# Two-image residual convolution encoder and decoder with group-normalised input

A Trainium2 kernel in raw Bass, and a series of changes to it. Each change is traced through the code, then its result is given.

The sync engine loads two images in three row groups each and streams sixteen weight arrays through the four slots of `raw`; the scalar engine scales them into `w_sb`, rounding those kept in two parts to a high part, and for these the vector engine forms the low part. For each image the vector engine takes `bn_stats`, the tensor engine multiplies them by `same_channel` so that the four pixel quadrants' statistics lie side by side in PSUM, and `bn_aggr` gives the moments that normalise the image into `flat0`. The convolutions are then cut into `PIECES`, each of them before the transposed ones accumulated in bank `piece.index % BANKS` and read from there by the vector engine, which rectifies those without a residual; at level 0 those without a residual are split further by the scalar and gpsimd engines, those with one by the scalar and vector engines. Level 1 works on high and low parts, level 2 on plain fp32, and two transposed convolutions produce `result`, which five DMAs store, four of them issued by the sync engine. Each engine runs its own program, and all order between engines comes from counted semaphores.

## The inputs

The reference program's inputs, by name, type and shape:

~~~text
x: float32 [2, 32, 64, 64]
L0_conv_e0b0c1: float32 [32, 32, 3, 3]
L0_conv_e0b0c2: float32 [32, 32, 3, 3]
L0_conv_e0b1c1: float32 [32, 32, 3, 3]
L0_conv_e0b1c2: float32 [32, 32, 3, 3]
L0_conv_e1b0c1: float32 [32, 32, 3, 3]
L0_conv_e1b0c2: float32 [32, 32, 3, 3]
L0_conv_e1b0ds: float32 [32, 32, 1, 1]
L0_conv_e1b1c1: float32 [32, 32, 3, 3]
L0_conv_e1b1c2: float32 [32, 32, 3, 3]
L0_conv_e2b0c1: float32 [32, 32, 3, 3]
L0_conv_e2b0c2: float32 [32, 32, 3, 3]
L0_conv_e2b0ds: float32 [32, 32, 1, 1]
L0_conv_e2b1c1: float32 [32, 32, 3, 3]
L0_conv_e2b1c2: float32 [32, 32, 3, 3]
L0_conv_dec0w: float32 [32, 32, 2, 2]
L0_conv_dec1w: float32 [32, 32, 2, 2]
~~~

## The kernel

This version passes the check below. Parts that the changes do not touch are left out, as marked.

~~~python
from contextlib import ExitStack
from concourse import mybir
F32 = mybir.dt.float32
F32R = mybir.dt.float32r
BF16 = mybir.dt.bfloat16
ACT = mybir.ActivationFunctionType
ALU = mybir.AluOpType
IMAGES, CH, SIDE = 2, 32, 64
P = 4 * CH
BLOCKS = [SIDE // 2, SIDE // 4, SIDE // 8]
ODD_ROWS = [b + 1 for b in BLOCKS]
ODD_COLS = [b + 1 for b in BLOCKS]
FLAT_PITCH = BLOCKS[0] + 1
FLAT = (BLOCKS[0] + 2) * FLAT_PITCH + 2
ODD0_PITCH = BLOCKS[0] + 1
PITCH = [b + 1 for b in BLOCKS]
MAP = [(b + 2) * (b + 1) + 2 for b in BLOCKS]
RUN = [(b + 1) * (b + 1) + 1 for b in BLOCKS]
EVEN_RUN = [b * (b + 1) for b in BLOCKS]
EARLY_RUN = 8 * PITCH[1]
BN_SCALE = float(1.0 / (1.0 + 0.001) ** 0.5)
GN_EPS = 1e-5
BANK = 512
BANKS = 8
STATS = 6
STATS_ROWS = [(0, 10), (10, 12), (22, 10)]
VALUES = STATS * len(STATS_ROWS)
NORM_ROWS = [(0, 12), (12, 20)]
LOW_ROWS = [(12, 11), (23, 9)]
WARM_UP = [22, 14]
FILL = 2
EARLY = 3
DEC0_BANKS = [4, 5, 6, 7]
BY_ACT = {3, 7}
STORES = [(0, 1), (1, 1), (3, 2), (5, 3)]
STORED_BY_ACT = 2
RAW_SLOTS = 4
RELU_SLOTS = 4
WEIGHTS = [
    ("e0b0c1", 4, 1.0), ("e0b0c2", 4, BN_SCALE ** 2), ("e0b1c1", 4, BN_SCALE), ("e0b1c2", 4, BN_SCALE),
    ("e1b0c1", 7, BN_SCALE), ("e1b0c2", 4, BN_SCALE), ("e1b0ds", 1, BN_SCALE),
    ("e1b1c1", 4, BN_SCALE), ("e1b1c2", 4, BN_SCALE),
    ("e2b0c1", 7, BN_SCALE), ("e2b0c2", 4, BN_SCALE), ("e2b0ds", 1, BN_SCALE),
    ("e2b1c1", 4, BN_SCALE), ("e2b1c2", 4, BN_SCALE),
    ("dec0w", 4, BN_SCALE), ("dec1w", 4, BN_SCALE ** 3),
]
STAGE_NAMES = [w[0] for w in WEIGHTS if not w[0].endswith("ds")]
STAGE = {name: s for s, name in enumerate(STAGE_NAMES)}
W_INDEX = {name: k for k, (name, _, _) in enumerate(WEIGHTS)}
def in_parts(k):
    return not WEIGHTS[k][0].startswith("e2") and WEIGHTS[k][0] != "dec0w"
WHOLE = [(1, 1), (1, 2), (2, 1), (2, 2), (0, 0)]
SIDES = [(0, 0, 2 * CH, 2 * CH, (0, 1)), (0, 2 * CH, 2 * CH, 2 * CH, (0, 2)),
         (1, 0, CH, CH, (1, 0)), (1, CH, 3 * CH, CH, (1, 0)),
         (1, 2 * CH, CH, CH, (2, 0)), (1, 3 * CH, 3 * CH, CH, (2, 0))]
SIDES_BY_ACT = {(1, 0): 2, (1, 1): 2, (2, 0): 3, (2, 1): 2}
class Stage:
    def __init__(self, name, kind, level, rows, residual=None, shortcut=None):
        self.name, self.kind, self.level, self.rows = name, kind, level, rows
        self.residual, self.shortcut = residual, shortcut
        self.together = level == 2 or kind in ("dec0", "dec1")
        self.direct = level > 0
        self.from_bank = self.direct and kind == "even"
        self.whole = name == "e1b1c2" or level == 2
        if kind in ("dec0", "dec1"):
            self.total = 2 if kind == "dec0" else 8
            return
        self.total = ODD_ROWS[level] if kind in ("odd", "down") else BLOCKS[level]
STAGES = [
    Stage("e0b0c1", "odd", 0, 11),
    Stage("e0b0c2", "even", 0, 16, residual="normed"),
    Stage("e0b1c1", "odd", 0, 11),
    Stage("e0b1c2", "even", 0, 16, residual="block0"),
    Stage("e1b0c1", "down", 1, 17),
    Stage("e1b0c2", "even", 1, 16, shortcut="e1b0ds"),
    Stage("e1b1c1", "odd", 1, 17),
    Stage("e1b1c2", "even", 1, 16, shortcut="identity"),
    Stage("e2b0c1", "down", 2, 9),
    Stage("e2b0c2", "even", 2, 8, shortcut="e2b0ds"),
    Stage("e2b1c1", "odd", 2, 9),
    Stage("e2b1c2", "even", 2, 8, shortcut="identity"),
    Stage("dec0w", "dec0", 1, 1),
    Stage("dec1w", "dec1", 0, 1),
]
RELU_WIDTH = STAGES[0].rows * ODD_COLS[0] + 1
class Piece:
    def __init__(self, stage, index, images, row, rows):
        self.stage, self.index, self.images, self.row, self.rows = stage, index, images, row, rows
def cut_pieces():
    pieces = []
    for s, stage in enumerate(STAGES):
        for images in [range(IMAGES)] if stage.together else [range(i, i + 1) for i in range(IMAGES)]:
            for row in range(0, stage.total, stage.rows):
                pieces.append(Piece(s, len(pieces), images, row, min(stage.rows, stage.total - row)))
    return pieces
PIECES = cut_pieces()
def last_piece(stage, images, last_row):
    return max(p.index for p in PIECES if p.stage == stage and p.images[0] <= images[-1]
               and images[0] <= p.images[-1] and p.row <= last_row)
def last_row_read(piece):
    stage = STAGES[piece.stage]
# ... lines 102 to 109 left out
def build(nc, x, consts, weights, out):
    ctx = ExitStack()
    with ctx:
        def sb(name, shape, dt=F32):
            return ctx.enter_context(nc.sbuf_tensor(name, shape, dt))
        def sem(name):
            return ctx.enter_context(nc.semaphore(name))
        x_sb = sb("x_sb", [P, IMAGES, 32, 32])
        normed = sb("normed", [P, IMAGES, 32, 32])
        block0 = sb("block0", [P, IMAGES, 32, 32])
        skip0 = sb("skip0", [P, 8, IMAGES, 2, 8, 8])
        skip1 = sb("skip1", [P, 2, 2, 2, IMAGES, 8, 8], F32R)
        result = sb("result", [P, 8, IMAGES * 2 * 64])
        split0 = sb("split0", [P, 2, IMAGES, 2, 2, MAP[1]], F32R)
        planes2 = sb("planes2", [P, IMAGES, 2, 2, MAP[2]])
        odd0 = sb("odd0", [P, 2, IMAGES, ODD_ROWS[0], ODD0_PITCH], F32R)
        flat1 = odd0[:].rearrange("p h i r c -> p (h i r c)")[:, 0:2 * IMAGES * MAP[1]].rearrange(
            "p (h i n) -> p h i n", h=2, i=IMAGES)
        flat2 = sb("flat2", [P, IMAGES, MAP[2]])
        odd2 = sb("odd2", [P, IMAGES, RUN[2]])
        corner2 = sb("corner2", [P, IMAGES, EVEN_RUN[2]])
        sides2 = sb("sides2", [P, 2, IMAGES, RUN[2]])
        last2 = sb("last2", [P, IMAGES, EVEN_RUN[2]])
        odd1_size, corner1_size = 2 * IMAGES * RUN[1], 2 * IMAGES * EVEN_RUN[1]
        shared = sb("shared", [P, 3 * odd1_size + corner1_size], F32R)
        flat0 = shared[:, 0:2 * IMAGES * FLAT].rearrange("p (h i n) -> p h i n", h=2, i=IMAGES)
        sides_1 = shared[:, 0:4 * IMAGES * RUN[1]].rearrange("p (s h i n) -> p s h i n", s=2, h=2, i=IMAGES)
        odd1 = shared[:, 2 * odd1_size:3 * odd1_size].rearrange("p (h i n) -> p h i n", h=2, i=IMAGES)
        corner1 = shared[:, 3 * odd1_size:3 * odd1_size + corner1_size].rearrange(
            "p (h i n) -> p h i n", h=2, i=IMAGES)
        odd = [odd0[:, :, :, :, 0:ODD_COLS[0]], odd1]
        up = shared[:, 3 * odd1_size:3 * odd1_size + 4 * 256].rearrange("p (h q n) -> p h q n", h=2, q=2)
        inside = [sb("inside0", [P, 1, ODD_ROWS[0] * PITCH[0]])] + \
            [sb(f"inside{v}", [P, v, RUN[v]]) for v in (1, 2)]
        zeros = sb("zeros", [P, BANK // 2], BF16)
        relu = sb("relu", [P, RELU_SLOTS, RELU_WIDTH])
        raw = sb("raw", [P, RAW_SLOTS, max(m for _, m, _ in WEIGHTS), P])
        w_sb = [sb(f"w_{n}", [P, 2, m, P], F32R) if in_parts(k) else sb(f"w_{n}", [P, 1, m, P])
                for k, (n, m, _) in enumerate(WEIGHTS)]
        same_channel = sb("same_channel", [P, P])
        quad_mask = sb("quad_mask", [P, 4])[:]
        eye_r = sb("eye_r", [P, P], F32R)
        stats = sb("stats", [P, IMAGES, VALUES])
        moments = sb("moments", [P, IMAGES, 2])
        eps4 = sb("eps4", [P, 2])
        scratch = sb("scratch", [P, IMAGES, 8])
        psum = ctx.enter_context(nc.psum_tensor("psum", [P, BANKS, BANK], F32))
        const_loaded = sem("const_loaded")
        eye_loaded = sem("eye_loaded")
        x_loaded = [[sem(f"x_loaded{i}_{h}") for h in range(len(STATS_ROWS))] for i in range(IMAGES)]
        w_loaded = [sem(f"w_loaded_{n}") for n, _, _ in WEIGHTS]
        zeros_set = sem("zeros_set")
        eye_ready = sem("eye_ready")
        ground_set = sem("ground_set")
        norm_step = sem("norm_step")
        stats_spread = sem("stats_spread")
        stats_summed = sem("stats_summed")
        moments_ready = sem("moments_ready")
        deviation = sem("deviation")
        scale_ready = sem("scale_ready")
        norm_ready = sem("norm_ready")
        norm_hi_first = sem("norm_hi_first")
        norm_hi = sem("norm_hi")
        norm_lo_first = sem("norm_lo_first")
        norm_lo = sem("norm_lo")
        w_hi = sem("w_hi")
        w_lo_first = sem("w_lo_first")
        w_lo = sem("w_lo")
        summed = sem("summed")
        relu_ready = sem("relu_ready")
        hi_ready = sem("hi_ready")
# ... lines 181 to 202 left out
        def wait_w_lo(engine, k):
            if k == 0:
                engine.wait_ge(w_lo_first, 1)
            else:
                engine.wait_ge(w_lo, sum(in_parts(j) for j in range(1, k + 1)))
        def wait_raw_free(engine, k):
            if in_parts(k):
                wait_w_lo(engine, k)
            else:
                engine.wait_ge(w_hi, k + 1)
        def lines_of(run, level):
            return run.rearrange("p (r c) -> p r c", c=PITCH[level])[:, :, 0:BLOCKS[level]]
        def flat_inside(half, images, row, rows):
            start = (row + 1) * FLAT_PITCH + 1
            lines = flat0[:, half, images[0], start:start + rows * FLAT_PITCH]
            return lines.rearrange("p (r c) -> p r c", c=FLAT_PITCH)[:, :, 0:BLOCKS[0]]
        def plane1_inside(half, image, i, j, row=0, rows=BLOCKS[1]):
            first = (row + 1) * PITCH[1] + 1
            return lines_of(split0[:, half, image, i, j, first:first + rows * PITCH[1]], 1)
        def planes1_inside(half, image, i, row=0, rows=BLOCKS[1]):
            first = (row + 1) * PITCH[1] + 1
            lines = split0[:, half, image, i, :, first:first + rows * PITCH[1]]
            return lines.rearrange("p j (r c) -> p j r c", c=PITCH[1])[:, :, :, 0:BLOCKS[1]]
        def planes2_inside(image, i):
            first = PITCH[2] + 1
            lines = planes2[:, image, i, :, first:first + EVEN_RUN[2]]
            return lines.rearrange("p j (r c) -> p j r c", c=PITCH[2])[:, :, :, 0:BLOCKS[2]]
        def map1_inside(half, image):
            first = PITCH[1] + 1
            return lines_of(flat1[:, half, image, first:first + EVEN_RUN[1]], 1)
        def maps2_inside():
            first = PITCH[2] + 1
            lines = flat2[:, :, first:first + EVEN_RUN[2]]
            return lines.rearrange("p i (r c) -> p i r c", c=PITCH[2])[:, :, :, 0:BLOCKS[2]]
# ... lines 237 to 245 left out
        def wait_half(engine, index, half):
            signal = made_by(PIECES[index], half)
            engine.wait_ge(signal, sum(made_by(p, half) is signal for p in PIECES[:index + 1]))
        def wait_relu(engine, index):
            stage = STAGES[PIECES[index].stage]
            if stage.from_bank or stage.whole:
                wait_half(engine, index, 1)
            else:
                engine.wait_ge(relu_ready, sum(not (STAGES[p.stage].from_bank or STAGES[p.stage].whole)
                                               for p in PIECES[:index + 1]))
        def bank_of(piece):
            return psum[:, piece.index % BANKS, :]
        def run_of(piece):
            stage = STAGES[piece.stage]
            if stage.level == 0:
                return piece.rows * ODD_COLS[0] if stage.kind == "odd" else piece.rows * BLOCKS[0]
            return (EVEN_RUN if stage.kind == "even" else RUN)[stage.level]
        def sums_of(piece):
            run = run_of(piece)
            if STAGES[piece.stage].level == 2:
                return bank_of(piece)[:, 0:IMAGES * run].rearrange("p (i n) -> p i n", i=IMAGES)
            return bank_of(piece)[:, 0:run]
        def relu_of(piece):
            run = run_of(piece)
            flat_relu = relu[:, piece.index % RELU_SLOTS, 0:len(piece.images) * run]
            return flat_relu.rearrange("p (i n) -> p i n", i=IMAGES) if len(piece.images) > 1 else flat_relu
        def rows_0(run, piece):
            return run.rearrange("p (r c) -> p r c", r=piece.rows)
        def fp32_of(piece):
            if STAGES[piece.stage].residual is not None:
                return block0[:, piece.images[0], piece.row:piece.row + piece.rows, :]
            return relu_of(piece) if STAGES[piece.stage].level else rows_0(relu_of(piece), piece)
        def split_of(piece, half):
            stage = STAGES[piece.stage]
            if stage.level == 0:
                if stage.kind == "odd":
                    return odd[0][:, half, piece.images[0], piece.row:piece.row + piece.rows, :]
                return flat_inside(half, piece.images, piece.row, piece.rows)
            return odd[1][:, half, piece.images[0]]
        def dec0_sums(row):
            return psum[:, DEC0_BANKS[2 * row]:DEC0_BANKS[2 * row] + 2, 0:128]
        def up_half(half, row):
            return up[:, half, row].rearrange("p (j n) -> p j n", j=2)
        def last_bank(n):
            return psum[:, n, 0:256]
        def skip0_of(n):
            return skip0[:, n].rearrange("p i j a b -> p (i j a b)")
        def side_copy(level, image, copy, run=None):
            side, to, start, count, (sy, sx) = copy
            run = (0, RUN[level]) if run is None else run
            first = sy // 2 * PITCH[level] + sx // 2
            if level == 2:
                return sides2[to:to + count, side, image], planes2[start:start + count, image, sy % 2, sx % 2,
                                                                   first:first + RUN[2]]
            source = split0[start:start + count, :, image, sy % 2, sx % 2, first + run[0]:first + run[1]]
            return sides_1[to:to + count, side, :, image, run[0]:run[1]], source.bitcast(F32)
        def corner_copy(level, image, q):
            first = PITCH[level] + 1
            if level == 2:
                return corner2[CH * q:CH * q + CH, image], planes2[0:CH, image, q // 2, q % 2,
                                                                   first:first + EVEN_RUN[2]]
            source = split0[0:CH, :, image, q // 2, q % 2, first:first + EVEN_RUN[1]]
            return corner1[CH * q:CH * q + CH, :, image], source.bitcast(F32)
        def skip1_source(i, j):
            first = PITCH[2] + 1
            lines = planes2[:, :, i, j, first:first + EVEN_RUN[2]]
            return lines.rearrange("p i (r c) -> p i r c", c=PITCH[2])[:, :, :, 0:BLOCKS[2]]
        def source_of_level(level, image):
            return last_piece(STAGE["e0b1c2" if level == 1 else "e1b1c2"], [image], BLOCKS[level - 1] - 1)
        LEVEL0 = [p for p in PIECES if STAGES[p.stage].level == 0 and STAGES[p.stage].kind != "dec1"]
        LAST = [p for p in PIECES if STAGES[p.stage].kind == "dec1"]
        LEVEL2 = {STAGES[p.stage].name: p for p in PIECES if STAGES[p.stage].level == 2}
        DEC0 = [p for p in PIECES if STAGES[p.stage].kind == "dec0"]
        spare = result[:].rearrange("p n c -> p (n c)")
        eye = spare[:, 4 * P:5 * P]
        spread = spare[:, 5 * P:5 * P + IMAGES * 4 * VALUES].rearrange("p (i q s) -> p i q s", i=IMAGES, q=4)
        block = ctx.enter_context(nc.Block())
        @block.sync
        def _(sp):
            def load_x(image):
                for n, (row, rows) in enumerate(STATS_ROWS):
                    sp.dma_start(x_sb[:, image, row:row + rows, :],
                                 x[:, image, row:row + rows, :]).then_inc(x_loaded[image][n], 16)
            load_x(0)
            sp.dma_start(same_channel[:], consts[:, 0:P]).then_inc(const_loaded, 16)
            for k, (name, products, _) in enumerate(WEIGHTS):
                if k >= RAW_SLOTS:
                    wait_raw_free(sp, k - RAW_SLOTS)
                sp.dma_start(raw[:, k % RAW_SLOTS, 0:products, :], weights[k][:]).then_inc(w_loaded[k], 16)
                if k == 0:
                    load_x(1)
                if k == 1:
                    sp.dma_start(eye, consts[:, P + 4:]).then_inc(eye_loaded, 16)
            for first, count in STORES:
                done = range(first + count)
                sp.wait_ge(result_ready, len([n for n in done if n not in BY_ACT]))
                if any(n in BY_ACT for n in done):
                    sp.wait_ge(result_added, len([n for n in done if n in BY_ACT]))
                sp.dma_start(out[:, first:first + count], result[:, first:first + count]).then_inc(stored, 16)
            sp.wait_ge(stored, 16 * (len(STORES) + 1))
        @block.gpsimd
        def _(pool):
            first = FLAT_PITCH + 1
            every = flat0.bitcast(F32).rearrange("p h i n -> p (h i) n")
            pool.memset(every[:, :, 0:first], 0.0)
            pool.memset(every[:, :, BLOCKS[0] * FLAT_PITCH + first - 1:], 0.0)
            pool.memset(every[:, :, first - 1 + FLAT_PITCH:BLOCKS[0] * FLAT_PITCH + 1:FLAT_PITCH],
                        0.0).then_inc(zeros_set, 1)
            def ground(lines, level):
                pitch, end = PITCH[level], (BLOCKS[level] + 1) * PITCH[level]
                pool.memset(lines[:, :, 0:pitch + 1], 0.0)
                pool.memset(lines[:, :, end:], 0.0)
                pool.memset(lines[:, :, 2 * pitch:end:pitch], 0.0).then_inc(zeros_set, 1)
            ground(split0[:].bitcast(F32).rearrange("p h i a b n -> p (h i a b) n"), 1)
            ground(planes2[:].rearrange("p i a b n -> p (i a b) n"), 2)
            ground(flat2[:], 2)
            for image in range(IMAGES):
                pool.wait_ge(norm_ready, 2 * image + 2)
                pool.wait_ge(norm_hi, image + 1)
                for row, rows in LOW_ROWS:
                    pool.tensor_tensor(flat_inside(1, [image], row, rows), normed[:, image, row:row + rows, :],
                                       flat_inside(0, [image], row, rows).bitcast(F32),
                                       ALU.subtract).then_inc(norm_lo, 1)
            for piece in LEVEL0:
                if STAGES[piece.stage].residual is None:
                    wait_half(pool, piece.index, 0)
                    pool.tensor_tensor(split_of(piece, 1), fp32_of(piece), split_of(piece, 0).bitcast(F32),
                                       ALU.subtract).then_inc(lo_ready, 1)
            pool.wait_ge(summed, last_piece(STAGE["e0b1c2"], range(IMAGES), BLOCKS[0] - 1) + 1)
            ground(flat1.bitcast(F32).rearrange("p h i n -> p (h i) n"), 1)
            wait_half(pool, last_piece(STAGE["e1b0c1"], range(IMAGES), 0), 1)
            for image in range(IMAGES):
                pool.wait_ge(skip0_scaled, image + 1)
                pool.tensor_tensor(normed[:, image], normed[:, image], x_sb[:, image], ALU.add).then_inc(skip0_added, 1)
            for i in range(2):
                pool.wait_ge(skip1_hi, i + 1)
                for j in range(2):
                    last = pool.tensor_tensor(skip1[:, 1, i, j], skip1_source(i, j), skip1[:, 0, i, j].bitcast(F32),
                                              ALU.subtract)
                last.then_inc(skip1_ready, 1)
            for count, n in enumerate(sorted(BY_ACT)):
                pool.wait_ge(skip0_ready, IMAGES)
                pool.wait_ge(result_relu, count + 1)
                pool.tensor_tensor(result[:, n], result[:, n], skip0_of(n), ALU.add).then_inc(result_added, 1)
        @block.scalar
        def _(act):
            def weights_hi(k):
                _, products, scale = WEIGHTS[k]
                act.wait_ge(w_loaded[k], 16)
                act.activation(w_sb[k][:, 0], raw[:, k % RAW_SLOTS, 0:products, :], ACT.Copy,
                               scale=scale).then_inc(w_hi, 1)
            def gather_corners(level, image, quadrants=range(4)):
                for q in quadrants:
                    last = act.activation(*corner_copy(level, image, q), ACT.Copy)
                if quadrants[-1] == 3:
                    last.then_inc(corner_ready, 1)
            def gather_sides(level, image):
                wait_half(act, source_of_level(level, image), 1)
                for copy in SIDES[:SIDES_BY_ACT[level, image]]:
                    target, source = side_copy(level, image, copy)
                    last = act.activation(target, source, ACT.Copy)
                last.then_inc(sides_by_act, 1)
            act.wait_ge(ground_set, 1)
            act.activation(scratch[:, 0, 7:8], eps4[:, 0:1], ACT.Sqrt)
            for image in range(IMAGES):
                act.wait_ge(moments_ready, image + 1)
                act.activation(scratch[:, image, 0:1], moments[:, image, 1:2], ACT.Sqrt,
                               bias=eps4[:, 0:1], scale=4.0).then_inc(deviation, 1)
# ... lines 414 to 438 left out
            def scale_skip0(image):
                act.activation(normed[:, image], block0[:, image], ACT.Relu, scale=BN_SCALE).then_inc(skip0_scaled, 1)
# ... lines 441 to 478 left out
        def _(dve):
            steps = [0]
            def step(instruction):
                steps[0] += 1
                instruction.then_inc(norm_step, 1)
                dve.wait_ge(norm_step, steps[0])
            def weights_lo(k):
                _, products, scale = WEIGHTS[k]
                dve.wait_ge(w_hi, k + 1)
                dve.scalar_tensor_tensor(out=w_sb[k][:, 1], in0=raw[:, k % RAW_SLOTS, 0:products, :], scalar=scale,
                                         in1=w_sb[k][:, 0].bitcast(F32), op0=ALU.mult,
                                         op1=ALU.subtract).then_inc(w_lo, 1)
            def add_stats(image):
                for n, (row, rows) in enumerate(STATS_ROWS):
                    dve.wait_ge(x_loaded[image][n], 16)
                    last = dve.bn_stats(stats[:, image, STATS * n:STATS * (n + 1)], x_sb[:, image, row:row + rows, :])
                step(last)
                dve.tensor_tensor(spread[:, image], stats[:, image].unsqueeze(1).to_broadcast([P, 4, VALUES]),
                                  quad_mask.unsqueeze(2).to_broadcast([P, 4, VALUES]),
                                  ALU.mult).then_inc(stats_spread, 1)
            def norm_rows(image, part):
                row, rows = NORM_ROWS[part]
                dve.tensor_scalar(normed[:, image, row:row + rows, :], x_sb[:, image, row:row + rows, :],
                                  moments[:, image, 0:1], scratch[:, image, 5:6], ALU.subtract,
                                  ALU.mult).then_inc(norm_ready, 1)
            def norm(image):
                dve.wait_ge(stats_summed, image + 1)
                dve.bn_aggr(moments[:, image], psum[:, BANKS - 1, 0:4 * VALUES]).then_inc(moments_ready, 1)
                mean, s = moments[:, image, 0:1], scratch[:, image]
                dve.wait_ge(moments_ready, image + 1)
                step(dve.tensor_scalar(s[:, 1:2], moments[:, image, 1:2], 4.0, 4.0 * GN_EPS, ALU.mult, ALU.add))
                dve.reciprocal(s[:, 3:4], s[:, 1:2]).then_inc(norm_step, 1)
                steps[0] += 1
                dve.wait_ge(deviation, image + 1)
                step(dve.reciprocal(s[:, 2:3], s[:, 0:1]))
                step(dve.scalar_tensor_tensor(out=s[:, 5:6], in0=s[:, 3:4], scalar=s[:, 0:1], in1=s[:, 2:3],
                                              op0=ALU.mult, op1=ALU.add))
                if image == 0:
                    dve.wait_ge(zeros_set, 1)
                row, rows = NORM_ROWS[0]
                dve.tensor_scalar(flat_inside(0, [image], row, rows), x_sb[:, image, row:row + rows, :], mean,
                                  s[:, 5:6], ALU.subtract, ALU.mult).then_inc(norm_hi_first, 1)
                dve.tensor_scalar(s[:, 6:7], s[:, 5:6], mean, -1.0, ALU.mult, ALU.mult).then_inc(scale_ready, 1)
                if image == 0:
                    dve.wait_ge(w_hi, 1)
                    dve.tensor_tensor(w_sb[0][:, 1], raw[:, 0, 0:4, :], w_sb[0][:, 0].bitcast(F32),
                                      ALU.subtract).then_inc(w_lo_first, 1)
            def norm_lo_rows(image):
                row, rows = NORM_ROWS[0]
                norm_rows(image, 0)
                dve.wait_ge(norm_ready, image * len(NORM_ROWS) + 1)
                dve.wait_ge(norm_hi_first, image + 1)
                dve.tensor_tensor(flat_inside(1, [image], row, rows), normed[:, image, row:row + rows, :],
                                  flat_inside(0, [image], row, rows).bitcast(F32),
                                  ALU.subtract).then_inc(norm_lo_first, 1)
                norm_rows(image, 1)
            dve.memset(zeros[:], 0.0)
            dve.memset(quad_mask, 0.0)
            dve.memset(eps4[:], 4.0 * GN_EPS).then_inc(ground_set, 1)
            def masks(levels):
                for v in levels:
                    last = dve.memset(inside[v][:], 1.0)
                step(last)
                for v in levels:
                    b = BLOCKS[v]
                    for m in range(IMAGES if v == 2 else 1):
                        mask = inside[v][:, m, 0:PITCH[v] ** 2].rearrange("p (r c) -> p r c", c=PITCH[v])
                        dve.memset(mask[0:64, 0, 0:b + 1], 0.0)
                        dve.memset(mask[64:128, b, 0:b + 1], 0.0)
                        if v > 0:
                            dve.memset(inside[v][:, m, RUN[v] - 1:], 0.0)
                        for i in range(2):
                            dve.memset(mask[64 * i:64 * i + 32, 1 - i:b + 1 - i, 0:1], 0.0)
                            last = dve.memset(mask[64 * i + 32:64 * i + 64, 1 - i:b + 1 - i, b:b + 1], 0.0)
                step(last)
            def side_copies(level, image, first, count):
                for copy in SIDES[first:first + count]:
                    last = dve.tensor_copy(*side_copy(level, image, copy))
                if first + count == len(SIDES):
                    last.then_inc(sides_by_dve, 1)
            def side_rests():
                first = SIDES_BY_ACT[1, 1]
                for copy in SIDES[first:-1]:
                    dve.tensor_copy(*side_copy(1, 1, copy))
                dve.tensor_copy(*side_copy(1, 1, SIDES[-1], (EARLY_RUN, RUN[1]))).then_inc(sides_by_dve, 1)
            masks([0])
            for q in range(4):
                last = dve.memset(quad_mask[CH * q:CH * q + CH, q:q + 1], 1.0)
            step(last)
            add_stats(0)
            norm(0)
            add_stats(1)
            norm_lo_rows(0)
            norm(1)
            norm_lo_rows(1)
            for piece in PIECES[:DEC0[0].index]:
                stage = STAGES[piece.stage]
                image, rows = piece.images[0], slice(piece.row, piece.row + piece.rows)
                dve.wait_ge(summed, piece.index + 1)
                sums = sums_of(piece)
                if stage.residual is None and not stage.from_bank and piece.index >= RELU_SLOTS:
                    before = PIECES[piece.index - RELU_SLOTS]
                    wait_half(dve, before.index, 1)
                if stage.level == 0:
# ... lines 583 to 585 left out
                elif stage.kind != "even":
                    mask = inside[stage.level][:] if stage.level == 2 else inside[1][:, 0]
                if stage.name == "e1b1c2":
                    pairs = sums.rearrange("p (r a c) -> p a r c", a=2, c=PITCH[1])
                    for i in range(2):
# ... lines 591 to 594 left out
                elif stage.name == "e2b0c2":
                    every = sums.rearrange("p i (r c) -> p i r c", c=PITCH[2])[:, :, :, 0:BLOCKS[2]]
                    dve.tensor_scalar(maps2_inside(), every, 0.0, None, ALU.max).then_inc(map_ready, 1)
                elif stage.name == "e2b1c2":
                    dve.tensor_scalar(last2[:], sums, 0.0, None, ALU.max).then_inc(map_ready, 1)
                elif stage.whole:
                    dve.scalar_tensor_tensor(out=odd2[:], in0=sums, scalar=0.0, in1=mask, op0=ALU.max,
                                             op1=ALU.mult).then_inc(map_ready, 1)
                elif stage.from_bank:
                    hi, lo = [map1_inside(half, image) for half in range(2)]
                    dve.tensor_scalar(hi, lines_of(sums, 1), 0.0, None, ALU.max).then_inc(hi_direct, 1)
                    wait_half(dve, piece.index, 0)
                    dve.scalar_tensor_tensor(out=lo, in0=lines_of(sums, 1), scalar=0.0, in1=hi.bitcast(F32),
                                             op0=ALU.max, op1=ALU.subtract).then_inc(lo_direct, 1)
                for target, signal in [] if stage.from_bank or stage.whole else \
                        ([(split_of(piece, 0), hi_direct)] if stage.direct else []) + [(fp32_of(piece), relu_ready)]:
                    if stage.kind in ("odd", "down"):
                        last = dve.scalar_tensor_tensor(out=target, in0=sums, scalar=0.0, in1=mask,
                                                        op0=ALU.max, op1=ALU.mult)
                    elif stage.residual == "normed":
                        dve.wait_ge(norm_ready, 2 * image + 2)
# ... lines 616 to 619 left out
                    last.then_inc(signal, 1)
                if 0 < piece.index < len(WEIGHTS) and in_parts(piece.index):
                    weights_lo(piece.index)
                if piece is LEVEL0[7]:
                    masks([1, 2])
                if piece is LEVEL0[-2]:
                    wait_half(dve, LEVEL0[-3].index, 1)
                    side_copies(1, 0, 2, 2)
                if stage.direct and not stage.from_bank and not stage.whole:
                    wait_relu(dve, piece.index)
                    wait_half(dve, piece.index, 0)
# ... lines 631 to 648 left out
                if piece is LEVEL0[-1]:
                    wait_half(dve, piece.index, 1)
                    side_rests()
                elif piece.index in (source_of_level(level, image) for level in (1, 2)) and piece is not LEVEL0[-3]:
                    wait_half(dve, piece.index, 1)
                    first = SIDES_BY_ACT[stage.level + 1, image]
                    side_copies(stage.level + 1, image, first, len(SIDES) - first)
                    if stage.level == 1 and image == 1:
                        for q in range(3):
                            last = dve.tensor_copy(*corner_copy(2, 1, q))
# ... lines 659 to 672 left out
        def _(pe):
            def products(target, terms, first=True, final=True, skip=False):
                for n, (w, moving) in enumerate(terms):
                    last = pe.matmul(target, w, moving, start=(first and n == 0),
                                     stop=(final and n == len(terms) - 1), skip_group_check=skip)
                return last
            def wait_source(piece, half):
                last = last_row_read(piece)
                if piece.stage == 0:
                    second = last >= NORM_ROWS[1][0]
                    pe.wait_ge(norm_lo_first if half else norm_hi_first, piece.images[0] + 1)
                    if second and half:
                        pe.wait_ge(norm_lo, 2 * piece.images[0] + (1 if last < sum(LOW_ROWS[0]) else 2))
                    elif second:
                        pe.wait_ge(norm_hi, piece.images[0] + 1)
                else:
                    wait_half(pe, last_piece(piece.stage - 1, piece.images, last), half)
            def sum_stats(image):
                pe.wait_ge(stats_spread, image + 1)
                pe.wait_ge(const_loaded, 16)
                pe.matmul(psum[:, BANKS - 1, 0:4 * VALUES], same_channel[:, 0:P],
                          spread[:, image].rearrange("p q s -> p (q s)"),
                          start=True, stop=True).then_inc(stats_summed, 1)
            def warm_up(count, bank=BANKS - 2):
                for _ in range(count):
                    pe.matmul(psum[:, bank, 0:256], zeros[:, 0:P], zeros[:, 0:256], start=True, stop=True)
            def dec1_round(row, part, moving, first=False, final=False):
                w = w_sb[W_INDEX["dec1w"]]
                for q in range(4):
                    lines = slice(CH * q, CH * q + CH)
                    last = pe.matmul(last_bank(4 * row + q), w[lines, part, q],
                                     moving[lines, row].rearrange("p (j i n) -> p i j n", j=2, i=IMAGES),
                                     start=first, stop=final, skip_group_check=True)
                return last
            skip_flat = skip1[:].rearrange("p h r j i a b -> p h r (j i a b)")
            skip_rounds = [(0, 0), (1, 0), (0, 1)]
            def skip_round(row, n):
                part, half = skip_rounds[n]
                dec1_round(row, part, skip_flat[:, half], first=(n == 0))
            pe.wait_ge(ground_set, 1)
            warm_up(WARM_UP[0])
            sum_stats(0)
            warm_up(WARM_UP[1])
            pe.wait_ge(zeros_set, 1)
            for piece in [p for p in PIECES[:DEC0[0].index] if STAGES[p.stage].level < 2]:
# ... lines 718 to 720 left out
                images, level = piece.images, stage.level
                if piece.index >= BANKS:
                    wait_relu(pe, piece.index - BANKS)
                if piece.stage == STAGE["e1b0c1"]:
                    pe.wait_ge(zeros_set, 4)
# ... lines 726 to 728 left out
                flat_columns = piece.rows * FLAT_PITCH + piece.rows * FLAT_PITCH % 2
                if stage.kind == "odd" and level == 0:
                    target = bank_of(piece)[:, 0:flat_columns]
                elif level == 0:
# ... lines 733 to 739 left out
                elif stage.shortcut is not None:
# ... lines 741 to 743 left out
                    terms = [(ds[:, 0, 0], hi), (ds[:, 1, 0], hi), (ds[:, 0, 0], lo)]
                shortcut_last = stage.shortcut is not None and stage.shortcut != "identity"
                started = len(terms) > 0 and not shortcut_last
                if started:
                    products(target, terms, final=False)
                shifts = 3 if stage.kind == "down" else 2
                def moving(half, s):
                    sy, sx = s // shifts, s % shifts
                    if stage.kind == "down":
                        first = sy // 2 * PITCH[1] + sx // 2
                        return split0[:, half, images[0], sy % 2, sx % 2, first:first + RUN[1]]
                    if stage.kind == "odd" and level == 0:
                        first = (piece.row + sy) * FLAT_PITCH + sx
                        return flat0[:, half, images[0], first:first + flat_columns]
# ... lines 758 to 805 left out
            def sums_2(name):
                piece = LEVEL2[name]
                wait_relu(pe, piece.index - BANKS)
                return sums_of(piece)
            def shifted(maps, s, run):
                first = s // 2 * PITCH[2] + s % 2
                return maps[:, :, first:first + run]
            def even_2(name, target, first):
                k = W_INDEX[name]
                pe.wait_ge(w_hi, k + 1)
                wait_half(pe, LEVEL2[name].index - 1, 0)
                products(target, [(w_sb[k][:, 0, s], shifted(odd2, s, EVEN_RUN[2])) for s in range(4)],
                         first=first).then_inc(summed, 1)
# ... lines 819 to 833 left out
            products(target, [(w[:, 0, len(WHOLE) + side], sides2[:, side]) for side in range(2)], first=False,
                     skip=True).then_inc(summed, 1)
            target = sums_2("e2b0c2")
            pe.wait_ge(w_hi, W_INDEX["e2b0ds"] + 1)
            pe.wait_ge(corner_by_dve, 1)
            pe.wait_ge(corner_ready, 2 * IMAGES)
            products(target, [(w_sb[W_INDEX["e2b0ds"]][:, 0, 0], corner2[:])], final=False)
            wait_relu(pe, LEVEL2["e2b0c2"].index + 1 - BANKS)
            warm_up(1, (LEVEL2["e2b0c2"].index + 1) % BANKS)
            even_2("e2b0c2", target, first=False)
            target = sums_2("e2b1c1")
            wait_relu(pe, last_piece(STAGE["e1b1c2"], range(IMAGES), 0))
            pe.wait_ge(skip1_ready, 1)
            wait_w_lo(pe, W_INDEX["dec1w"])
# ... lines 848 to 859 left out
            def dec0_quadrant(q):
                of_q = slice(CH * q, CH * q + CH)
                return pe.matmul(psum[:, DEC0_BANKS[q], 0:128], w[of_q, 0, q], lines[of_q], start=True, stop=True)
# ... lines 863 to 873 left out
            pe.wait_ge(up_lo, 1)
            dec1_round(0, 0, up[:, 1], final=True).then_inc(last_summed, 1)
            pe.wait_ge(up_lo, 2)
            pe.wait_ge(skip1_ready, 2)
# ... lines 878 to 881 left out
            dec1_round(1, 1, up[:, 0])
            dec1_round(1, 0, up[:, 1], final=True).then_inc(last_summed, 1)
def blocks_of(image_map):
    n, c, h, w = image_map.shape
    return image_map.reshape(n, c, h // 2, 2, w // 2, 2).transpose(3, 5, 1, 0, 2, 4).reshape(4 * c, n, h // 2, w // 2)
# ... lines 887 to 897 left out
def pack_sides(packed):
    import numpy as np
    whole = [packed[:, 3 * sy + sx] for sy, sx in WHOLE]
    pairs = np.zeros((P, 2, P), packed.dtype)
    for side, to, start, count, (sy, sx) in SIDES:
        pairs[to:to + count, side] = packed[start:start + count, 3 * sy + sx]
    return np.concatenate([np.stack(whole, 1), pairs], 1)
def shortcut_blocks(w):
    import numpy as np
    packed = np.zeros((4, w.shape[1], 1, 4, w.shape[0]), w.dtype)
    for q in range(4):
        packed[q, :, 0, q, :] = w[:, :, 0, 0].T
    return packed.reshape(4 * w.shape[1], 1, 4 * w.shape[0])
def deconv_blocks(w):
    import numpy as np
    packed = np.zeros((4, w.shape[0], 4, 4 * w.shape[1]), w.dtype)
    for q in range(4):
        packed[q, :, q, :] = w.transpose(0, 2, 3, 1).reshape(w.shape[0], -1)
    return packed.reshape(4 * w.shape[0], 4, 4 * w.shape[1])
def kernel(**inputs):
# ... lines 918 to 939 left out
    ap = {n: nc.dram_tensor(n, a.shape, F32, kind="ExternalInput").ap() for n, a in arrays.items()}
    out = nc.dram_tensor("out", (P, 8, IMAGES * 2 * 64), F32, kind="ExternalOutput").ap()
# ... lines 942 to 946 left out
~~~

## The check

Each version is built for the chip and then run in the instruction-level simulator with its race detector on. The run must end, and the outputs must be finite and agree with the reference within bounds. A version can fail by a data race (a PSUM bank conflict among them), a semaphore race, a deadlock, NaN or inf, wrong values, a read of memory that it has not written, or a refusal by the build. The simulator fills memory that was never written with NaN and refuses most reads of bytes that still belong to an earlier tile.

## Change 1, to the kernel above

~~~diff
--- before.py
+++ after.py
@@ -27,7 +27,8 @@
 VALUES = STATS * len(STATS_ROWS)
 NORM_ROWS = [(0, 12), (12, 20)]
 LOW_ROWS = [(12, 11), (23, 9)]
-WARM_UP = [22, 14]
+WARM_UP = [18, 14]
+STATS_BANKS = [4, 5, 6, 7]
 FILL = 2
 EARLY = 3
 DEC0_BANKS = [4, 5, 6, 7]
@@ -147,7 +148,6 @@
         w_sb = [sb(f"w_{n}", [P, 2, m, P], F32R) if in_parts(k) else sb(f"w_{n}", [P, 1, m, P])
                 for k, (n, m, _) in enumerate(WEIGHTS)]
         same_channel = sb("same_channel", [P, P])
-        quad_mask = sb("quad_mask", [P, 4])[:]
         eye_r = sb("eye_r", [P, P], F32R)
         stats = sb("stats", [P, IMAGES, VALUES])
         moments = sb("moments", [P, IMAGES, 2])
@@ -162,7 +162,7 @@
         eye_ready = sem("eye_ready")
         ground_set = sem("ground_set")
         norm_step = sem("norm_step")
-        stats_spread = sem("stats_spread")
+        stats_ready = sem("stats_ready")
         stats_summed = sem("stats_summed")
         moments_ready = sem("moments_ready")
         deviation = sem("deviation")
@@ -318,7 +318,6 @@
         DEC0 = [p for p in PIECES if STAGES[p.stage].kind == "dec0"]
         spare = result[:].rearrange("p n c -> p (n c)")
         eye = spare[:, 4 * P:5 * P]
-        spread = spare[:, 5 * P:5 * P + IMAGES * 4 * VALUES].rearrange("p (i q s) -> p i q s", i=IMAGES, q=4)
         block = ctx.enter_context(nc.Block())
         @block.sync
         def _(sp):
@@ -492,10 +491,7 @@
                 for n, (row, rows) in enumerate(STATS_ROWS):
                     dve.wait_ge(x_loaded[image][n], 16)
                     last = dve.bn_stats(stats[:, image, STATS * n:STATS * (n + 1)], x_sb[:, image, row:row + rows, :])
-                step(last)
-                dve.tensor_tensor(spread[:, image], stats[:, image].unsqueeze(1).to_broadcast([P, 4, VALUES]),
-                                  quad_mask.unsqueeze(2).to_broadcast([P, 4, VALUES]),
-                                  ALU.mult).then_inc(stats_spread, 1)
+                last.then_inc(stats_ready, 1)
             def norm_rows(image, part):
                 row, rows = NORM_ROWS[part]
                 dve.tensor_scalar(normed[:, image, row:row + rows, :], x_sb[:, image, row:row + rows, :],
@@ -503,7 +499,7 @@
                                   ALU.mult).then_inc(norm_ready, 1)
             def norm(image):
                 dve.wait_ge(stats_summed, image + 1)
-                dve.bn_aggr(moments[:, image], psum[:, BANKS - 1, 0:4 * VALUES]).then_inc(moments_ready, 1)
+                dve.bn_aggr(moments[:, image], psum[:, STATS_BANKS[0]:STATS_BANKS[3] + 1, 0:VALUES]).then_inc(moments_ready, 1)
                 mean, s = moments[:, image, 0:1], scratch[:, image]
                 dve.wait_ge(moments_ready, image + 1)
                 step(dve.tensor_scalar(s[:, 1:2], moments[:, image, 1:2], 4.0, 4.0 * GN_EPS, ALU.mult, ALU.add))
@@ -533,7 +529,6 @@
                                   ALU.subtract).then_inc(norm_lo_first, 1)
                 norm_rows(image, 1)
             dve.memset(zeros[:], 0.0)
-            dve.memset(quad_mask, 0.0)
             dve.memset(eps4[:], 4.0 * GN_EPS).then_inc(ground_set, 1)
             def masks(levels):
                 for v in levels:
@@ -562,9 +557,6 @@
                     dve.tensor_copy(*side_copy(1, 1, copy))
                 dve.tensor_copy(*side_copy(1, 1, SIDES[-1], (EARLY_RUN, RUN[1]))).then_inc(sides_by_dve, 1)
             masks([0])
-            for q in range(4):
-                last = dve.memset(quad_mask[CH * q:CH * q + CH, q:q + 1], 1.0)
-            step(last)
             add_stats(0)
             norm(0)
             add_stats(1)
@@ -688,12 +680,14 @@
                 else:
                     wait_half(pe, last_piece(piece.stage - 1, piece.images, last), half)
             def sum_stats(image):
-                pe.wait_ge(stats_spread, image + 1)
+                pe.wait_ge(stats_ready, image + 1)
                 pe.wait_ge(const_loaded, 16)
-                pe.matmul(psum[:, BANKS - 1, 0:4 * VALUES], same_channel[:, 0:P],
-                          spread[:, image].rearrange("p q s -> p (q s)"),
-                          start=True, stop=True).then_inc(stats_summed, 1)
-            def warm_up(count, bank=BANKS - 2):
+                for q in range(4):
+                    of_q = slice(CH * q, CH * q + CH)
+                    last = pe.matmul(psum[:, STATS_BANKS[q], 0:VALUES], same_channel[of_q, 0:P], stats[of_q, image],
+                                     start=True, stop=True)
+                last.then_inc(stats_summed, 1)
+            def warm_up(count, bank=STATS_BANKS[0] - 1):
                 for _ in range(count):
                     pe.matmul(psum[:, bank, 0:256], zeros[:, 0:P], zeros[:, 0:256], start=True, stop=True)
             def dec1_round(row, part, moving, first=False, final=False):
~~~

The masked `spread` copy and its single statistics matmul are replaced by four 32-partition matmuls into the banks of `STATS_BANKS`, which `bn_aggr` reads together; the warm-up bank and count change. Two things are to be checked: whether banks 4 to 7 keep the sums of `sum_stats` until `bn_aggr` has read them, and whether `stats_ready` covers all three `bn_stats` writes of an image.

`sum_stats` writes `psum[:, STATS_BANKS[q], 0:VALUES]` for four q, so banks 4 to 7 get 18 columns each, and `bn_aggr` reads exactly those 4 x 18 values. The Trainium skill's page "PSUM — Partial Sum Buffer" has matmuls complete in program order, so the `stats_summed` increment on the fourth covers all four.

The default warm-up bank is `STATS_BANKS[0] - 1`, which is 3, and image 0's three pieces of the first stage use banks 0 to 2. Pieces 3 to 5 belong to image 1, for which `wait_source` asks `norm_hi_first` to reach 2; `norm(1)` raises it after waiting for its own `moments_ready`. A `sum_stats(1)` waits for `stats_ready` at 2, raised after `norm(0)` waited for `moments_ready` at 1. Pieces 6 and 7, in banks 6 and 7, follow these on the tensor engine. Both reads therefore finish before their banks are rewritten.

The three `bn_stats` write columns 0:6, 6:12 and 12:18, each after its own `x_loaded` wait. `last.then_inc(stats_ready, 1)` sits on the third. VectorE's queue is strict FIFO and the increment fires on completion, so all 18 columns are covered.

Verdict: it passes the check.

Result: the version passed the check.

## Change 2, to the kernel above

~~~diff
--- before.py
+++ after.py
@@ -533,7 +533,6 @@
                                   ALU.subtract).then_inc(norm_lo_first, 1)
                 norm_rows(image, 1)
             dve.memset(zeros[:], 0.0)
-            dve.memset(quad_mask, 0.0)
             dve.memset(eps4[:], 4.0 * GN_EPS).then_inc(ground_set, 1)
             def masks(levels):
                 for v in levels:
~~~

The `dve.memset(quad_mask, 0.0)` ahead of the `eps4` memset is removed, and the four later memsets of 1.0 into `quad_mask` stay. Two things are to be checked: whether every element of `quad_mask` that the multiply in `add_stats` reads has been written by then, and whether `ground_set` still follows the writes to `zeros` and `eps4` that its waiters use.

`quad_mask` is a `[P, 4]` tensor of 512 elements. The four remaining memsets write `quad_mask[CH * q:CH * q + CH, q:q + 1]`, which is 32 partitions by one column each, 128 elements in all. Every partition thus has one column set to 1.0 and three columns with no writer.

The multiply in `add_stats` takes `quad_mask.unsqueeze(2).to_broadcast([P, 4, VALUES])`, so each partition reads all four columns, 18 times each. The step after the memsets orders the 128 written elements, but the other 384 have never been written when `add_stats(0)` reads them. They are the zeros that should keep each quadrant out of the other three groups of `spread`. On a chip, leftover bytes there would be multiplied into the statistics as well.

`ground_set` rides on the `eps4` memset, which still follows `dve.memset(zeros[:], 0.0)`. By the Trainium skill's page "PSUM — Partial Sum Buffer" the VectorE queue is strict FIFO, so the tensor engine's use of `zeros` and the scalar engine's use of `eps4` stay covered. The read of the mask is what breaks.

Verdict: it reads memory that it has not written, or goes out of bounds.

Result: the version read memory that it had not written, or went out of bounds.

~~~text
RuntimeError: Attempt to read data for sbuf tensor quad_mask (id: 44) accessed memory that's partially uninitialized
~~~

## Change 3, on top of change 1

~~~diff
--- before.py
+++ after.py
@@ -332,6 +332,7 @@
                     wait_raw_free(sp, k - RAW_SLOTS)
                 sp.dma_start(raw[:, k % RAW_SLOTS, 0:products, :], weights[k][:]).then_inc(w_loaded[k], 16)
                 if k == 0:
+                    sp.wait_ge(w_loaded[0], 16)
                     load_x(1)
                 if k == 1:
                     sp.dma_start(eye, consts[:, P + 4:]).then_inc(eye_loaded, 16)
@@ -687,7 +688,7 @@
                     last = pe.matmul(psum[:, STATS_BANKS[q], 0:VALUES], same_channel[of_q, 0:P], stats[of_q, image],
                                      start=True, stop=True)
                 last.then_inc(stats_summed, 1)
-            def warm_up(count, bank=STATS_BANKS[0] - 1):
+            def warm_up(count, bank=BANKS - 2):
                 for _ in range(count):
                     pe.matmul(psum[:, bank, 0:256], zeros[:, 0:P], zeros[:, 0:256], start=True, stop=True)
             def dec1_round(row, part, moving, first=False, final=False):
~~~

The sync engine now waits for `w_loaded[0]` before `load_x(1)`, and the default bank of `warm_up` changes from `STATS_BANKS[0] - 1` to `BANKS - 2`. Two things are to be checked: whether each bank in `STATS_BANKS` keeps the sums of `sum_stats` until `bn_aggr` has read them, and whether `w_loaded[0]` reaches 16 without anything that depends on `load_x(1)`.

`BANKS - 2` is 6, and `STATS_BANKS` is [4, 5, 6, 7], so warm-ups now write columns 0:256 of the bank that holds quadrant 2's sums. The tensor engine issues `warm_up(WARM_UP[0])` with 18 matmuls, then the four of `sum_stats(0)`, the last of which raises `stats_summed`, then 14 more from `warm_up(WARM_UP[1])`. No wait stands between that increment and those 14; the next one is `pe.wait_ge(zeros_set, 1)`, after them.

`norm(0)` waits only for `stats_summed` at 1, which covers the first 22 matmuls. Its `bn_aggr` then reads banks 4 to 7 on all 128 partitions while the 14 later writes to bank 6 are unordered against it. The Trainium skill's page "PSUM — Partial Sum Buffer" calls such a pair on one bank and quadrant a collision that corrupts the read. These matmuls also overwrite columns 0:18 with zero products.

The load of `weights[0]` is issued before `sp.wait_ge(w_loaded[0], 16)`, with no slot wait for k = 0, and it alone supplies the 16. That wait holds; bank 6 is the race.

Verdict: it fails with a data race.

Result: the version failed with a data race.

~~~text
PsumBankConflict: PSUM bank conflict (core 0): DVE READ(psum) and the earlier PE WRITE(psum) both use PSUM bank 6, partitions 0-31, and nothing orders them: the earlier instruction is PE instruction #36 and engine DVE is only synchronized with PE instructions through #22. Two engines may not access one 2048-byte PSUM bank within the same 32-partition quadrant at the same time, reads included and whether or not their bytes overlap (here partitions 0-127 on PE and 0-127 on DVE): the bank is one single-ported RAM per partition and the hardware does not arbitrate. On trn2 the NEFF runs to completion and NRT reports TRAINIUM_NC_ERROR_TYPE_PSUM_COLLISION (NRT_EXEC_COMPLETED_WITH_ERR, code 1004), a colliding read can return corrupted data and a colliding Activation or DVE write is mostly dropped; measured for every pairing of a PE write, an Activation read or write and a DVE read or write in one block, clean across quadrants and across banks. Order the two with a semaphore wait, or put them on different banks. (neuron-cc's scheduler fences such pairs, in a pass concourse does not run; Tile serializes the accesses to each PSUM bank.)
[cut]
~~~
